# Projections phase: evacuation of the V units moved from VectorE to ScalarE, with the ring and x-transpose handshakes adapted

A Trainium2 kernel in raw Bass, reviewed for correctness before it was run.

## The reference

~~~python
import numpy as np
import jax
import jax.numpy as jnp
def _softmax(x, axis=-1):
    return jax.nn.softmax(x, axis=axis)
def _gelu(x):
    return jax.nn.gelu(x, approximate=True)
def _silu(x):
    return jax.nn.silu(x)
def _sigmoid(x):
    return jax.nn.sigmoid(x)
def _layernorm(x, axis=-1, eps=1e-05):
    m = jnp.mean(x, axis=axis, keepdims=True)
    v = jnp.var(x, axis=axis, keepdims=True)
    return (x - m) / jnp.sqrt(v + eps)
def _scatter_add(tgt, idx, src, axis=0):
    return tgt.at[idx].add(src)
def _segment_sum(src, seg, n):
    return jax.ops.segment_sum(src, seg, n)
kernel_name = 'mk_seq_preln_d1_jaxref_r2_9c740d'
def setup_inputs(seed: int=0):
    np.random.seed(seed)
    _w = jnp.asarray
    def _L0_attn_setup():
        import jax, jax.numpy as jnp
        import numpy as np
        D_MODEL, N_HEADS = (512, 16)
        D_H = D_MODEL // N_HEADS
        D_HR = D_H // 2
        D_LATENT = 128
        THETA = 10000.0
        def rope(x, theta=THETA):
            S, d = (x.shape[-2], x.shape[-1])
            inv = theta ** (-jnp.arange(0, d, 2, dtype=jnp.float32) / d)
            ang = jnp.arange(S, dtype=jnp.float32)[:, None] * inv
            cos, sin = (jnp.cos(ang), jnp.sin(ang))
            x1, x2 = (x[..., 0::2], x[..., 1::2])
            r1 = x1 * cos - x2 * sin
            r2 = x1 * sin + x2 * cos
            return jnp.stack([r1, r2], axis=-1).reshape(x.shape)
        key = jax.random.key(seed)
        ks = jax.random.split(key, 9)
        s = lambda fan_in: 1.0 / np.sqrt(fan_in)
        return {'x': jax.random.normal(ks[0], (4, 1024, D_MODEL), jnp.float32), 'W_DQ': jax.random.normal(ks[1], (D_MODEL, D_LATENT), jnp.float32) * s(D_MODEL), 'W_UQ': jax.random.normal(ks[2], (D_LATENT, N_HEADS * D_H), jnp.float32) * s(D_LATENT), 'W_QR': jax.random.normal(ks[3], (D_LATENT, N_HEADS * D_HR), jnp.float32) * s(D_LATENT), 'W_DKV': jax.random.normal(ks[4], (D_MODEL, D_LATENT), jnp.float32) * s(D_MODEL), 'W_UK': jax.random.normal(ks[5], (D_LATENT, N_HEADS * D_H), jnp.float32) * s(D_LATENT), 'W_UV': jax.random.normal(ks[6], (D_LATENT, N_HEADS * D_H), jnp.float32) * s(D_LATENT), 'W_KR': jax.random.normal(ks[7], (D_MODEL, D_HR), jnp.float32) * s(D_MODEL), 'W_O': jax.random.normal(ks[8], (N_HEADS * D_H, D_MODEL), jnp.float32) * s(N_HEADS * D_H)}
    _L0_attn_in = _L0_attn_setup()
    def _L0_ffn_setup():
        import jax, jax.numpy as jnp
        import numpy as np
        BLOCK = 16
        _GRID = jnp.array([0.0, 0.5, 1.0, 1.5, 2.0, 3.0, 4.0, 6.0], dtype=jnp.float32)
        _MID = jnp.array([0.25, 0.75, 1.25, 1.75, 2.5, 3.5, 5.0], dtype=jnp.float32)
        def fp4_quant_dequant(x):
            shape = x.shape
            xb = x.reshape(shape[:-1] + (shape[-1] // BLOCK, BLOCK))
            scale = jnp.max(jnp.abs(xb), axis=-1, keepdims=True) / 6.0
            scale = jnp.maximum(scale, jnp.float32(1e-12))
            xn = xb / scale
            idx = jnp.searchsorted(_MID, jnp.abs(xn))
            q = _GRID[idx] * jnp.sign(xn) * scale
            return q.reshape(shape)
        def fp4_linear(x, w):
            xq = fp4_quant_dequant(x)
            wq = fp4_quant_dequant(w)
            return jnp.einsum('bsk,nk->bsn', xq, wq)
        key = jax.random.key(seed)
        k1, k2, k3, k4 = jax.random.split(key, 4)
        H, I = (512, 1408)
        x = jax.random.normal(k1, (4, 2048, H), dtype=jnp.float32)
        w_gate = jax.random.normal(k2, (I, H), dtype=jnp.float32) * 0.02
        w_up = jax.random.normal(k3, (I, H), dtype=jnp.float32) * 0.02
        w_down = jax.random.normal(k4, (H, I), dtype=jnp.float32) * 0.02
        return {'x': x, 'w_gate': w_gate, 'w_up': w_up, 'w_down': w_down}
    _L0_ffn_in = _L0_ffn_setup()
    _d = {'L0_attn_x': _L0_attn_in['x'], 'L0_attn_W_DQ': _L0_attn_in['W_DQ'], 'L0_attn_W_UQ': _L0_attn_in['W_UQ'], 'L0_attn_W_QR': _L0_attn_in['W_QR'], 'L0_attn_W_DKV': _L0_attn_in['W_DKV'], 'L0_attn_W_UK': _L0_attn_in['W_UK'], 'L0_attn_W_UV': _L0_attn_in['W_UV'], 'L0_attn_W_KR': _L0_attn_in['W_KR'], 'L0_attn_W_O': _L0_attn_in['W_O'], 'L0_ffn_w_gate': _L0_ffn_in['w_gate'], 'L0_ffn_w_up': _L0_ffn_in['w_up'], 'L0_ffn_w_down': _L0_ffn_in['w_down']}
    _x0 = _d['L0_attn_x']
    _d['L0_attn_x'] = jax.random.normal(jax.random.fold_in(jax.random.key(seed), 1), (8, 1024, 512), dtype=_x0.dtype)
    del _x0
    return _d
def reference(L0_attn_x, L0_attn_W_DQ, L0_attn_W_UQ, L0_attn_W_QR, L0_attn_W_DKV, L0_attn_W_UK, L0_attn_W_UV, L0_attn_W_KR, L0_attn_W_O, L0_ffn_w_gate, L0_ffn_w_up, L0_ffn_w_down):
    def _L0_attn_ref(x, W_DQ, W_UQ, W_QR, W_DKV, W_UK, W_UV, W_KR, W_O):
        import jax, jax.numpy as jnp
        import numpy as np
        D_MODEL, N_HEADS = (512, 16)
        D_H = D_MODEL // N_HEADS
        D_HR = D_H // 2
        D_LATENT = 128
        THETA = 10000.0
        def rope(x, theta=THETA):
            S, d = (x.shape[-2], x.shape[-1])
            inv = theta ** (-jnp.arange(0, d, 2, dtype=jnp.float32) / d)
            ang = jnp.arange(S, dtype=jnp.float32)[:, None] * inv
            cos, sin = (jnp.cos(ang), jnp.sin(ang))
            x1, x2 = (x[..., 0::2], x[..., 1::2])
            r1 = x1 * cos - x2 * sin
            r2 = x1 * sin + x2 * cos
            return jnp.stack([r1, r2], axis=-1).reshape(x.shape)
        B, S, _ = x.shape
        d_qk = D_H + D_HR
        c_q = x @ W_DQ
        Qc = (c_q @ W_UQ).reshape(B, S, N_HEADS, D_H).transpose(0, 2, 1, 3)
        Qr = (c_q @ W_QR).reshape(B, S, N_HEADS, D_HR).transpose(0, 2, 1, 3)
        Qr = rope(Qr)
        c_kv = x @ W_DKV
        Kc = (c_kv @ W_UK).reshape(B, S, N_HEADS, D_H).transpose(0, 2, 1, 3)
        Kr = rope((x @ W_KR)[:, None, :, :])
        Kr = jnp.broadcast_to(Kr, (B, N_HEADS, S, D_HR))
        V = (c_kv @ W_UV).reshape(B, S, N_HEADS, D_H).transpose(0, 2, 1, 3)
        Q = jnp.concatenate([Qc, Qr], axis=-1)
        K = jnp.concatenate([Kc, Kr], axis=-1)
        scores = jnp.einsum('bhqd,bhkd->bhqk', Q, K)
        scores = jnp.clip(scores, -80.0, 80.0)
        causal = jnp.tril(jnp.ones((S, S), dtype=bool))
        scores = jnp.where(causal, scores, -jnp.inf)
        weights = jax.nn.softmax(scores / jnp.sqrt(jnp.float32(d_qk)), axis=-1)
        attn = jnp.einsum('bhqk,bhkd->bhqd', weights, V)
        attn = attn.transpose(0, 2, 1, 3).reshape(B, S, N_HEADS * D_H)
        return attn @ W_O
    def _L0_ffn_ref(x, w_gate, w_up, w_down):
        import jax, jax.numpy as jnp
        import numpy as np
        BLOCK = 16
        _GRID = jnp.array([0.0, 0.5, 1.0, 1.5, 2.0, 3.0, 4.0, 6.0], dtype=jnp.float32)
        _MID = jnp.array([0.25, 0.75, 1.25, 1.75, 2.5, 3.5, 5.0], dtype=jnp.float32)
        def fp4_quant_dequant(x):
            shape = x.shape
            xb = x.reshape(shape[:-1] + (shape[-1] // BLOCK, BLOCK))
            scale = jnp.max(jnp.abs(xb), axis=-1, keepdims=True) / 6.0
            scale = jnp.maximum(scale, jnp.float32(1e-12))
            xn = xb / scale
            idx = jnp.searchsorted(_MID, jnp.abs(xn))
            q = _GRID[idx] * jnp.sign(xn) * scale
            return q.reshape(shape)
        def fp4_linear(x, w):
            xq = fp4_quant_dequant(x)
            wq = fp4_quant_dequant(w)
            return jnp.einsum('bsk,nk->bsn', xq, wq)
        gate = fp4_linear(x, w_gate)
        y = fp4_linear(x, w_up)
        h = jax.nn.silu(gate) * y
        return fp4_linear(h, w_down)
    x = L0_attn_x
    x = x + _L0_attn_ref(_layernorm(x, axis=-1), L0_attn_W_DQ, L0_attn_W_UQ, L0_attn_W_QR, L0_attn_W_DKV, L0_attn_W_UK, L0_attn_W_UV, L0_attn_W_KR, L0_attn_W_O)
    x = x + _L0_ffn_ref(_layernorm(x, axis=-1), L0_ffn_w_gate, L0_ffn_w_up, L0_ffn_w_down)
    return x
_drawn_inputs = setup_inputs
def setup_inputs(seed=0):
    import zlib
    import numpy as np
    out = dict(_drawn_inputs(seed))
    spreads = {}
    factors = {}
    for name, (base, spread) in spreads.items():
        noise = np.random.default_rng([zlib.crc32(name.encode()), seed]).standard_normal(out[name].shape)
        drawn = base * np.exp(spread * noise) if base else spread * noise
        out[name] = jnp.asarray(drawn.astype(out[name].dtype))
    for name, factor in factors.items():
        out[name] = (out[name] * factor).astype(out[name].dtype)
    return out
~~~

## The kernel before

This version passed the check below.

Parts that the change does not touch are left out, as marked.

~~~python
from contextlib import ExitStack
import numpy as np
import concourse.bass as bass
from concourse import mybir
F32 = mybir.dt.float32
F32R = mybir.dt.float32r
I32 = mybir.dt.int32
ALU = mybir.AluOpType
ACT = mybir.ActivationFunctionType
AX_X = mybir.AxisListType.X
P = 128
BANK = 512
S = 1024
D = 512
HEADS, DH, DR = 16, 32, 16
LAT = 128
DC = D // P
NI = 4
GROUPS = HEADS // NI
F = 1408
FC = F // P
QB = 16
LN_EPS = 1e-5
CLIP = 80.0
SCALE = 1.0 / float(np.sqrt(np.float32(DH + DR)))
P_MAX = float(np.exp(CLIP * SCALE))
P_MIN = float(np.exp(-CLIP * SCALE))
def rope_tables():
    inv = np.power(np.float32(10000.0), -np.arange(0, DR, 2, dtype=np.float32) / np.float32(DR)).astype(np.float32)
    ang = np.arange(S, dtype=np.float32)[:, None] * inv
    cos, sin = np.cos(ang).T, np.sin(ang).T
    c = np.repeat(cos, 2, axis=0)
    s = np.repeat(sin, 2, axis=0)
    s[0::2] *= -1.0
    return np.ascontiguousarray(np.stack([np.tile(c, (P // DR, 1)), np.tile(s, (P // DR, 1))]).astype(np.float32))
def own(eng, sem, count):
    eng.wait_ge(sem, count)
MAGIC = float(2 ** 22)
TIES = float(1.0 - 2.0 ** -23)
MIN_SCALE = float(np.float32(1e-12))
SIXTH = float(np.float32(1.0) / np.float32(6.0))
EXPONENT, TOP_MANTISSA = 0x7F800000, 0x00400000
SCALES_STEPS, ROUND_STEPS = 4, 3
def blocks_of(ap):
    return ap.rearrange("p (n e) -> p n e", e=QB)
def spread(scales, n):
    return scales.unsqueeze(2).to_broadcast([P, n, QB])
def fp4_scales(dve, x, amax, scale, inv, sem, base):
    dve.tensor_reduce(amax, blocks_of(x), AX_X, ALU.max, apply_absolute_value=True).then_inc(sem, 1)
    own(dve, sem, base + 1)
    dve.tensor_scalar(scale, amax, SIXTH * MAGIC, MIN_SCALE * MAGIC, ALU.mult, ALU.max).then_inc(sem, 1)
    own(dve, sem, base + 2)
    dve.reciprocal(inv, scale).then_inc(sem, 1)
    own(dve, sem, base + 3)
    dve.tensor_scalar(inv, inv, TIES, None, ALU.mult).then_inc(sem, 1)
def fp4_round(dve, y, big, tmp, sem, base):
    bits = big.bitcast(I32)
    dve.tensor_scalar(bits, bits, EXPONENT, TOP_MANTISSA, ALU.bitwise_and, ALU.bitwise_or).then_inc(sem, 1)
    own(dve, sem, base + 1)
    dve.scalar_tensor_tensor(out=tmp, in0=big, scalar=1.5, in1=y, op0=ALU.max, op1=ALU.add).then_inc(sem, 1)
    own(dve, sem, base + 2)
    dve.scalar_tensor_tensor(out=y, in0=big, scalar=1.5, in1=tmp, op0=ALU.max, op1=ALU.subtract,
                             reverse1=True).then_inc(sem, 1)
RING1 = 4
UNITS1 = ["C", "KR", "X0", "X1", "K0", "K1", "Q0", "Q1", "R0", "R1", "V0", "V1"]
UNITS1_LAST = [u for u in UNITS1 if u[0] != "X"]
HI1 = ["C", "X0", "X1", "K0", "K1", "Q0", "Q1"]
STORES1 = 14 * 16
def projections(nc, t, B):
    with ExitStack() as ctx:
        def sb(name, shape, dt=F32):
            return ctx.enter_context(nc.sbuf_tensor("sb_" + name, shape, dt))
        def sem(name):
            return ctx.enter_context(nc.semaphore(name))
        O_LAT, O_KR, O_UQ, O_UK, O_UV, O_QR = 0, 1024, 1536, 2048, 2560, 3072
        NW = O_QR + 512
        ring = [ctx.enter_context(nc.psum_tensor(f"p1_ring{i}", [P, 2, BANK], F32)) for i in range(RING1)]
        w_hi = sb("w_hi", [P, NW], F32R)
        w_lo = sb("w_lo", [P, NW], F32R)
        kr_raw = sb("kr_raw", [P, DC, DR])
        ident = sb("ident", [P, P])
        xin = sb("xin", [P, 2, 2, D])
        xhat = sb("xhat", [P, 2, 2, D])
        stats = sb("stats", [P, 4, 6])
        moments = sb("moments", [P, 4, 2])
        vareps = sb("vareps", [P, 4])
        rstd = sb("rstd", [P, 4])
        mhalf = sb("mhalf", [P, 4])
        xt_hi = sb("xt_hi", [P, DC, BANK], F32R)
        xt_lo = sb("xt_lo", [P, DC, BANK], F32R)
        c_hi = sb("c_hi", [P, 2, BANK], F32R)
        c_lo = sb("c_lo", [P, 2, BANK], F32R)
        cos_sin = sb("cos_sin", [P, 2, S])
        turned = sb("turned", [P, 3, 2, BANK])
        kq_out = sb("kq_out", [P, 2, 2, 2, 4, BANK])
        r_out = sb("r_out", [P, 2, 2, 2, BANK])
        kr_out = sb("kr_out", [P, 2, 2, BANK])
        v_out = sb("v_out", [P, 2, 4, BANK])
        w_raw = v_out.rearrange("p a b c -> p (a b c)")[:, 0:NW]
        s_w = sem("w_loaded")
        s_kr = sem("kr_dup")
        s_whi = sem("w_hi_done")
        s_wlo = sem("w_lo_done")
        s_id = sem("consts_loaded")
        x_loaded = [sem(f"x_loaded{u}") for u in range(2)]
        xin_free = sem("xin_free")
        s_stat = sem("stats_done")
        stats_seen = sem("p1_stats_seen")
        s_rstd = sem("rstd_done")
        s_xhat = sem("xhat_done")
        ps_ready = sem("p1_ps_ready")
        ps_free = sem("p1_ps_free")
        act_hi = sem("act_hi")
        rope_sum = sem("rope_sum")
        rope_hi = sem("rope_hi")
        rope_lo = sem("rope_lo")
        stored = [sem(f"stored{h}") for h in range(2)]
        x_v = t["x"].rearrange("b (h u s p) d -> b h u p s d", h=2, u=2, p=P)
        kq_v = t["kq"].rearrange("k s (b m i) p t -> k s b (i p) m t", m=GROUPS, i=NI)
        rq_v = t["rq"].rearrange("s (b m i) r t -> s b (i r) m t", m=2, i=8)
        v_v = t["v"].rearrange("(b g) (t p) d -> b t p g d", g=GROUPS, p=P)
        def unit(n, pos):
            return n * len(UNITS1) + (2 + pos)
        def units_of(last):
            return UNITS1_LAST if last else UNITS1
        def slot(units, u):
            return (2 + units.index(u)) % RING1
        def blocks(eng, body):
            if B > 1:
                with eng.Fori(0, B - 1, 1) as b:
                    for half in range(2):
                        body(b * 2 + half, b, half, False)
            body(2 * B - 2, B - 1, 0, False)
            body(2 * B - 1, B - 1, 1, True)
        def is_last(b):
            return isinstance(b, int) and b == B - 1
        block = ctx.enter_context(nc.Block())
        @block.sync
        def _(sp):
            def load_x(b, half):
                for u in range(2):
                    sp.dma_start(xin[:, u], x_v[b, half, u]).then_inc(x_loaded[u], 16)
            def chunks(w):
                return w.rearrange("(c p) n -> p c n", p=P)
            lat = w_raw[:, O_LAT:O_KR].rearrange("p (c k n) -> p c k n", c=DC, k=2)
            sp.dma_start(lat[:, :, 0, :], chunks(t["W_DQ"])).then_inc(s_w, 16)
            sp.dma_start(lat[:, :, 1, :], chunks(t["W_DKV"])).then_inc(s_w, 16)
            sp.dma_start(kr_raw[:], chunks(t["W_KR"])).then_inc(s_w, 16)
            sp.dma_start(w_raw[:, O_UQ:O_UK], t["W_UQ"]).then_inc(s_w, 16)
            sp.dma_start(w_raw[:, O_UK:O_UV], t["W_UK"]).then_inc(s_w, 16)
            sp.dma_start(w_raw[:, O_UV:O_QR], t["W_UV"]).then_inc(s_w, 16)
            sp.dma_start(w_raw[:, O_QR:O_QR + 256], t["W_QR"]).then_inc(s_w, 16)
            sp.dma_start(ident[:], t["ident"]).then_inc(s_id, 16)
            sp.dma_start(cos_sin[:], t["rope"].rearrange("k p t -> p k t")).then_inc(s_id, 16)
            load_x(0, 0)
            sp.wait_ge(xin_free, 2)
            load_x(0, 1)
            def body(n, b, half, last):
# ... lines 159 to 164 left out
                for s in range(2):
                    for copy in range(2):
                        sp.dma_start(t["kr"][s, b * 2 + copy, :, cols],
                                     kr_out[0:DR, half, s, :]).then_inc(stored[half], 16)
                for k, name in enumerate(("K1", "Q1")):
                    sp.wait_ge(ps_free, unit(n, units.index(name)) + RING1 + 1)
                    for s in range(2):
                        sp.dma_start(kq_v[k, s, b, :, :, cols], kq_out[:, half, k, s]).then_inc(stored[half], 16)
                sp.wait_ge(rope_lo, n * 3 + 3 + 3)
                for s in range(2):
                    sp.dma_start(rq_v[s, b, :, :, cols], r_out[:, half, s]).then_inc(stored[half], 16)
                sp.wait_ge(ps_free, unit(n, units.index("V1")) + RING1 + 1)
                for j in range(4):
                    sp.dma_start(v_v[b, half * 4 + j],
                                 v_out[:, half, j].rearrange("p (g d) -> p g d", g=GROUPS)).then_inc(stored[half], 16)
            blocks(sp, body)
            for h in range(2):
                sp.wait_ge(stored[h], STORES1 * (B + 1))
        @block.gpsimd
        def _(pool):
            pool.memset(mhalf[:], -0.5).then_inc(s_rstd, 1)
            pool.sem_inc(rope_lo, 3)
            pool.wait_ge(s_rstd, 1)
            def inverse_deviation(m):
# ... lines 189 to 191 left out
            def body(n, b, half, last):
# ... lines 193 to 195 left out
                for k, name in enumerate(("KR", "R0", "R1")):
                    if name == "KR":
                        tu = turned[0:DR, k]
                        lo = kr_out[0:DR, half, 1, :]
                        hi = kr_out[0:DR, half, 0, :]
                    else:
                        tu = turned[:, k]
                        lo = r_out[:, half, 1, k - 1, :]
                        hi = r_out[:, half, 0, k - 1, :]
                    pool.wait_ge(ps_free, unit(n, units.index(name)) + RING1 + 1)
                    pool.tensor_tensor(tu[:, 0, :], tu[:, 0, :], tu[:, 1, :], ALU.add).then_inc(rope_sum, 1)
                    pool.wait_ge(rope_hi, n * 3 + k + 1)
                    pool.tensor_tensor(lo, tu[:, 0, :], hi, ALU.subtract).then_inc(rope_lo, 1)
            blocks(pool, body)
        @block.scalar
        def _(act):
            act.wait_ge(s_kr, 7)
            act.copy(w_hi[:], w_raw).then_inc(s_whi, 1)
            def round_x(u, number, ring_slot):
                act.wait_ge(ps_ready, number + 1)
                src = ring[ring_slot][:].rearrange("p s (c q) -> p s c q", c=DC)
                dst = xt_hi[:, :, u * 256:(u + 1) * 256].rearrange("p c (s q) -> p s c q", s=2)
                for s in range(2):
                    i = act.copy(dst[:, s], src[:, s])
                i.then_inc(act_hi, 1)
            for u in range(2):
                round_x(u, u, u)
            def body(n, b, half, last):
                units = units_of(last)
                act.wait_ge(stored[half], b * STORES1 + STORES1)
                for name in units:
                    number = unit(n, units.index(name))
                    ps = ring[slot(units, name)]
                    if name == "C":
                        act.wait_ge(ps_ready, number + 1)
                        act.copy(c_hi[:], ps[:]).then_inc(act_hi, 1)
                    elif name[0] == "X":
                        round_x(int(name[1]), number, slot(units, name))
                    elif name[0] in "KQ" and name != "KR":
                        k, m = "KQ".index(name[0]), int(name[1])
                        act.wait_ge(ps_ready, number + 1)
                        act.copy(kq_out[:, half, k, 0, 2 * m:2 * m + 2, :].bitcast(F32R), ps[:]).then_inc(act_hi, 1)
                    if name in ("K1", "R1", "V1"):
                        k = ("K1", "R1", "V1").index(name)
                        src = turned[0:DR, 0, 0, :] if k == 0 else turned[:, k, 0, :]
                        dst = kr_out[0:DR, half, 0, :] if k == 0 else r_out[:, half, 0, k - 1, :]
                        act.wait_ge(rope_sum, n * 3 + k + 1)
                        act.copy(dst.bitcast(F32R), src).then_inc(rope_hi, 1)
            blocks(act, body)
        @block.vector
        def _(dve):
            dve.sem_inc(ps_free, RING1)
            dve.sem_inc(stored[0], STORES1)
            dve.sem_inc(stored[1], STORES1)
            dve.wait_ge(s_w, 7 * 16)
            krw = w_raw[:, O_KR:O_UQ].rearrange("p (c n) -> p c n", c=DC)
            dve.memset(krw[:, :, 64:128], 0.0).then_inc(s_kr, 1)
            dve.tensor_copy(krw[:, :, 0:16], kr_raw[:]).then_inc(s_kr, 1)
            dve.memset(krw[:, :, 16:32], 0.0).then_inc(s_kr, 1)
            for parity in range(2):
                dve.tensor_copy(krw[:, :, 32 + parity:48:2], kr_raw[:, :, 1 - parity:DR:2]).then_inc(s_kr, 1)
            dve.memset(krw[:, :, 48:64], 0.0).then_inc(s_kr, 1)
            qr = w_raw[:, O_QR:O_QR + 256].rearrange("p (n e) -> p n e", e=2)
            qs = w_raw[:, O_QR + 256:NW].rearrange("p (n e) -> p n e", e=2)
            dve.tensor_copy(qs[:, :, 0], qr[:, :, 1])
            dve.tensor_copy(qs[:, :, 1], qr[:, :, 0]).then_inc(s_kr, 1)
            dve.wait_ge(s_whi, 1)
            dve.tensor_tensor(w_lo[:], w_raw, w_hi[:].bitcast(F32), ALU.subtract).then_inc(s_wlo, 1)
            dve.wait_ge(s_wlo, 1)
            def row_stats(m):
                for u in range(2):
                    dve.wait_ge(x_loaded[u], m * 16 + 16)
                    for s in range(2):
                        dve.bn_stats(stats[:, 2 * u + s, :], xin[:, u, s, :]).then_inc(s_stat, 1)
                own(dve, s_stat, m * 9 + 4)
                dve.sem_inc(stats_seen, 1)
                for j in range(4):
                    dve.bn_aggr(moments[:, j, :], stats[:, j, :]).then_inc(s_stat, 1)
                own(dve, s_stat, m * 9 + 8)
                dve.tensor_scalar(vareps[:], moments[:, :, 1], LN_EPS, None, ALU.add).then_inc(s_stat, 1)
            def normalise(m):
                dve.wait_ge(s_rstd, m + 2)
                for u in range(2):
                    for s in range(2):
                        j = 2 * u + s
                        i = dve.tensor_scalar(xhat[:, u, s, :], xin[:, u, s, :], moments[:, j, 0:1], rstd[:, j:j + 1],
                                              ALU.subtract, ALU.mult)
                        if s == 1:
                            i.then_inc(xin_free, 1)
            def rest_of_x(u, number, where, hi_count):
                dve.wait_ge(act_hi, hi_count)
                src = ring[where][:].rearrange("p s (c q) -> p s c q", c=DC)
                dst = xt_lo[:, :, u * 256:(u + 1) * 256].rearrange("p c (s q) -> p s c q", s=2)
                hi = xt_hi[:, :, u * 256:(u + 1) * 256].rearrange("p c (s q) -> p s c q", s=2)
                for s in range(2):
                    i = dve.tensor_tensor(dst[:, s], src[:, s], hi[:, s].bitcast(F32), ALU.subtract)
                i.then_inc(ps_free, 1)
            row_stats(0)
            normalise(0)
            for u in range(2):
                rest_of_x(u, u, u, u + 1)
            def body(n, b, half, last):
                units = units_of(last)
                his = [u for u in HI1 if u in units]
                if not last:
                    row_stats(n + 1)
                dve.wait_ge(stored[half], b * STORES1 + STORES1)
                for name in units:
                    number = unit(n, units.index(name))
                    ps = ring[slot(units, name)]
                    if name in HI1:
                        hi_count = n * len(HI1) + (2 + his.index(name) + 1)
                    if name == "C":
                        dve.wait_ge(act_hi, hi_count)
                        dve.tensor_tensor(c_lo[:], ps[:], c_hi[:].bitcast(F32), ALU.subtract).then_inc(ps_free, 1)
                        if not last:
                            normalise(n + 1)
                    elif name in ("KR", "R0", "R1"):
                        k = ("KR", "R0", "R1").index(name)
                        pos = slice(half * BANK, (half + 1) * BANK)
                        dve.wait_ge(ps_ready, number + 1)
                        dve.wait_ge(rope_lo, n * 3 + k + 1)
                        if name == "KR":
                            dve.tensor_tensor(turned[0:DR, 0, 0, :], ps[0:DR, 0, :], cos_sin[0:DR, 0, pos], ALU.mult)
                            dve.tensor_tensor(turned[0:DR, 0, 1, :], ps[32:32 + DR, 0, :], cos_sin[32:32 + DR, 1, pos],
                                              ALU.mult).then_inc(ps_free, 1)
                        else:
                            dve.tensor_tensor(turned[:, k, 0, :], ps[:, 0, :], cos_sin[:, 0, pos], ALU.mult)
                            dve.tensor_tensor(turned[:, k, 1, :], ps[:, 1, :], cos_sin[:, 1, pos],
                                              ALU.mult).then_inc(ps_free, 1)
                    elif name[0] == "X":
                        rest_of_x(int(name[1]), number, slot(units, name), hi_count)
                    elif name[0] == "V":
                        m = int(name[1])
                        dve.wait_ge(ps_ready, number + 1)
                        dve.tensor_copy(v_out[:, half, 2 * m:2 * m + 2, :], ps[:]).then_inc(ps_free, 1)
                    else:
                        k, m = "KQ".index(name[0]), int(name[1])
                        dve.wait_ge(act_hi, hi_count)
                        pair = slice(2 * m, 2 * m + 2)
                        dve.tensor_tensor(kq_out[:, half, k, 1, pair, :], ps[:], kq_out[:, half, k, 0, pair, :],
                                          ALU.subtract).then_inc(ps_free, 1)
            dve.wait_ge(s_id, 32)
            blocks(dve, body)
        @block.tensor
        def _(pe):
            pe.wait_ge(s_id, 32)
            def transposes(m, u, number, where):
                pe.wait_ge(xin_free, m * 2 + u + 1)
                pe.wait_ge(ps_free, number + 1)
                for s in range(2):
                    for c in range(DC):
                        i = pe.transpose(ring[where][:, s, c * P:(c + 1) * P], xhat[:, u, s, c * P:(c + 1) * P], ident[:])
                i.then_inc(ps_ready, 1)
            for u in range(2):
                transposes(0, u, u, u)
            def three(out, pairs):
                for j, (w, m) in enumerate(pairs):
                    for q, (a, c) in enumerate(((w[0], m[0]), (w[0], m[1]), (w[1], m[0]))):
                        i = pe.matmul(out, a, c, start=(j == 0 and q == 0), stop=(j == len(pairs) - 1 and q == 2))
                return i
            def w(off):
                return (w_hi[:, off:off + P], w_lo[:, off:off + P])
            def body(n, b, half, last):
                units = units_of(last)
                his = [u for u in HI1 if u in units]
                for name in units:
                    number = unit(n, units.index(name))
                    ps = ring[slot(units, name)]
                    if name[0] == "X":
                        transposes(n + 1, int(name[1]), number, slot(units, name))
                        continue
                    pe.wait_ge(ps_free, number + 1)
                    xt = [(xt_hi[:, c, :], xt_lo[:, c, :]) for c in range(DC)]
                    cq, ckv = ((c_hi[:, k, :], c_lo[:, k, :]) for k in range(2))
                    if name == "C":
                        pe.wait_ge(ps_free, unit(n, -1) + RING1 + 1)
                        for k in range(2):
                            i = three(ps[:, k, :], [(w(O_LAT + (2 * c + k) * P), xt[c]) for c in range(DC)])
                    elif name == "KR":
                        i = three(ps[:, 0, :], [(w(O_KR + c * P), xt[c]) for c in range(DC)])
                    elif name[0] in "KQ":
                        if name == "K0":
                            pe.wait_ge(ps_free, unit(n, units.index("C")) + RING1 + 1)
                        off, c = (O_UK, ckv) if name[0] == "K" else (O_UQ, cq)
                        for s in range(2):
                            i = three(ps[:, s, :], [(w(off + (2 * int(name[1]) + s) * P), c)])
                    elif name[0] == "R":
                        for k in range(2):
                            i = three(ps[:, k, :], [(w(O_QR + 256 * k + int(name[1]) * P), cq)])
                    else:
                        for s in range(2):
                            tok = slice((2 * int(name[1]) + s) * P, (2 * int(name[1]) + s + 1) * P)
                            i = three(ps[:, s, :], [((ckv[0][:, tok], ckv[1][:, tok]),
                                                     (w_hi[:, O_UV:O_QR], w_lo[:, O_UV:O_QR]))])
                    i.then_inc(ps_ready, 1)
            pe.wait_ge(s_wlo, 1)
            blocks(pe, body)
RING2 = 3
PROBS = 4
HALF = S // BANK
STEPS = [(half, j, max(0, P * (j - 4 * half))) for half in range(HALF) for j in range(4 * half + 4)]
NS = len(STEPS)
LOADS2 = 21 * 16
RECIPS = 4
def attention(nc, t, B):
    with ExitStack() as ctx:
        def sb(name, shape, dt=F32):
            return ctx.enter_context(nc.sbuf_tensor("sb_" + name, shape, dt))
        def sem(name):
            return ctx.enter_context(nc.semaphore(name))
        scores = [ctx.enter_context(nc.psum_tensor(f"scores{i}", [P, 2, BANK], F32)) for i in range(RING2)]
        ps_o = ctx.enter_context(nc.psum_tensor("ps_o", [P, BANK], F32))
        ps_d = ctx.enter_context(nc.psum_tensor("ps_d", [P, BANK], F32))
        kpack = [sb(f"kpack{s}", [P, NI, S], F32R) for s in range(2)]
        qpack = [sb(f"qpack{s}", [P, NI, S], F32R) for s in range(2)]
        q_rest = [sb(f"q_rest{s}", [P, S], F32R) for s in range(2)]
        k_rest = [sb(f"k_rest{s}", [P, NI, S], F32R) for s in range(2)]
# ... lines 414 to 419 left out
        WP = t["w_all"].shape[-1]
# ... lines 421 to 534 left out
        def _(act):
            act.sem_inc(sc_free, RING2)
            act.sem_inc(od_free, 1)
            for h in range(HALF):
                act.sem_inc(at_stored[h], 16)
            for h in range(2):
                act.sem_inc(w_stored[h], 16)
            def exponentials(it2, s, k):
                number = step_no(it2, s, k)
# ... lines 544 to 550 left out
            def copy_out(it2, s, half):
                act.wait_ge(pv_done, step_no(it2, s, NS if half else 4) + PROBS)
                act.wait_ge(at_stored[half], it2 * 32 + (s * 16 + 16))
                act.copy(o_sb[:, half, :], ps_o[:])
                act.copy(d_sb[:, half, :], ps_d[:]).then_inc(od_free, 1)
            exponentials(0, 0, 0)
            def body(it2, s, first, last):
                for k in range(NS):
                    if k + 1 < NS:
                        exponentials(it2, s, k + 1)
                    elif not last:
                        exponentials(*following(it2, s), 0)
                    if k == 6:
# ... lines 564 to 569 left out
        def _(dve):
# ... lines 571 to 598 left out
            def body(it2, s, first, last):
# ... lines 600 to 606 left out
                for k in range(NS):
                    if k in (0, 1) and not first:
                        then = after(before, 1)
                    elif k in (4, 5):
                        then = after((it2, s), 0)
                    else:
                        then = lambda: None
                    if k + 1 < NS:
                        clip(it2, s, k + 1, then)
                    elif not last:
                        clip(*following(it2, s), 0, then)
                    piece_no = it2 * 2 + s
# ... lines 619 to 631 left out
        def _(pe):
            pe.sem_inc(pv_done, PROBS)
            pe.wait_ge(s_cst, 3)
            def score(it2, s, k, pair):
# ... lines 636 to 680 left out
TILES = S // P
UNROLL3 = 4
SLICES = [(0, 512), (512, 1024), (1024, F)]
HT_CHUNKS = [(0, 8), (8, FC)]
X_STEPS = 1 + SCALES_STEPS + 1 + ROUND_STEPS + 1
def feed_forward(nc, t, B):
    with ExitStack() as ctx:
        def sb(name, shape, dt=F32):
            return ctx.enter_context(nc.sbuf_tensor("sb_" + name, shape, dt))
        def sem(name):
            return ctx.enter_context(nc.semaphore(name))
        ring = [ctx.enter_context(nc.psum_tensor(f"p3_ring{i}", [P, 2, BANK], F32)) for i in range(RING3)]
# ... lines 693 to 699 left out
        with ExitStack() as prep:
            def psem(name):
                return prep.enter_context(nc.semaphore(name))
# ... lines 703 to 744 left out
            def _(act):
                act.wait_ge(s_wo, 16)
                act.copy(wo_hi[:], x1[:]).then_inc(s_wo_hi, 1)
                for n, job in enumerate(jobs):
                    act.wait_ge(turned, n + 1)
                    act.copy(split_at(job)[0], ring[n % 4][:, 0, 0:job[3]].rearrange("p (c q) -> p c q", q=P)).then_inc(hi, 1)
            @block.vector
            def _(dve):
# ... lines 753 to 779 left out
        at_rest = sem("at_rest")
        ps_ready = sem("p3_ps_ready")
        ps_free = sem("p3_ps_free")
        ln_steps = sem("ln_steps")
# ... lines 784 to 797 left out
        def flags(q, r):
            return (isinstance(q, int) and q * UNROLL3 + r == 0,
                    isinstance(q, int) and q * UNROLL3 + r == tiles - 1)
        def exists(q, r):
            return not isinstance(q, int) or 0 <= q * UNROLL3 + r < tiles
        def place(q, r, name):
            i = q * UNROLL3 + r if isinstance(q, int) else None
            if i == -1:
                return UNITS3_BEFORE.index(name)
# ... lines 807 to 833 left out
        def _(sp):
# ... lines 835 to 839 left out
            def store(b, j):
                q, r = b * HALF + j // UNROLL3, j % UNROLL3
                sp.wait_ge(ps_free, number(q, r + 1, "DN") + RING3 + 1)
                sp.sem_inc(result_seen, 1)
                b, j = (b - 1, j + TILES) if j < 0 else (b, j)
                sp.dma_start(out_v[b, j], x1[:, r % 4, :]).then_inc(stored[r % 4], 16)
# ... lines 846 to 869 left out
        def _(pool):
            pool.memset(mhalf[:], -0.5).then_inc(s_rstd, 1)
            pool.wait_ge(s_rstd, 1)
            for i in range(4):
                pool.sem_inc(stored[i], 16)
            def rest_of_attention(q, r):
                pool.wait_ge(at_rounded, count(q, r, 1, 1))
# ... lines 877 to 906 left out
        def _(act):
            def round_attention(q, r):
                act.wait_ge(in_loaded[r % 2], count(q, r // 2 * 2, 16, 32))
                if exists(q, r - 1):
                    act.wait_ge(ps_ready, number(q, r - 2, "WO") + 1)
                act.copy(at_hi[:], at_in[:, r % 2]).then_inc(at_rounded, 1)
            def magic_x(q, r):
                act.wait_ge(x_chain, count(q, r, X_STEPS, 1 + SCALES_STEPS + 1))
# ... lines 915 to 921 left out
            def silu_of(q, r, s):
                a, b = SLICES[s]
                act.wait_ge(ps_ready, number(q, r, f"G{s}") + 1)
                if not (flags(q, r)[0] and s < 2):
                    before = number(q, r, "G0") if s == 2 else number(q, r - 1, f"G{s + 1}")
# ... lines 927 to 929 left out
            def round_x(q, r, it):
                act.wait_ge(ps_ready, number(*it, "XT") + 1)
                act.copy(xt_hi[:], ring[where(*it, "XT")][:, 0, :].rearrange("p (c q) -> p c q", c=DC)).then_inc(x_hi, 1)
            def round_hidden(q, r, j):
                a, b = HT_CHUNKS[j]
                name = f"HT{j}"
                act.wait_ge(ps_ready, number(q, r, name) + 1)
                src = ring[where(q, r, name)][:].rearrange("p s (c q) -> p (s c) q", q=P)
                act.copy(ht_hi[:, a:b], src[:, 0:b - a]).then_inc(ht_rounded, 1)
            round_attention(0, 0)
            magic_x(0, 0)
# ... lines 941 to 963 left out
        def _(dve):
            dve.sem_inc(ps_free, RING3)
            def read_out(q, r, name):
                dve.wait_ge(ps_ready, number(q, r, name) + 1)
                return ring[where(q, r, name)]
            def residual(q, r, it):
# ... lines 970 to 973 left out
                dve.tensor_tensor(x, ps[:, 0, :], x_in[:, r % 2, :], ALU.add).then_inc(ps_free, 1)
                own(dve, ps_free, number(*it, "WO") + RING3 + 1)
                dve.bn_stats(stats[:], x).then_inc(ln_steps, 1)
                own(dve, ln_steps, count(q, r, 3, 1))
                dve.sem_inc(stats_seen, 1)
                dve.bn_aggr(moments[:], stats[:]).then_inc(ln_steps, 1)
                own(dve, ln_steps, count(q, r, 3, 2))
                dve.tensor_scalar(vareps[:], moments[:, 1:2], LN_EPS, None, ALU.add).then_inc(ln_steps, 1)
            def x_to_y(q, r):
                n = count(q, r, X_STEPS)
                dve.wait_ge(s_rstd, count(q, r, 1, 2))
                dve.tensor_scalar(xq[:], x1[:, r % 4, :], moments[:, 0:1], rstd[:], ALU.subtract,
                                  ALU.mult).then_inc(x_chain, 1)
                own(dve, x_chain, n + 1)
                fp4_scales(dve, xq[:], x_amax[:], x_scale[:], x_inv[:], x_chain, n + 1)
                own(dve, x_chain, n + 1 + SCALES_STEPS)
                x = blocks_of(xq[:])
                dve.tensor_tensor(x, x, spread(x_inv[:], D // QB), ALU.mult).then_inc(x_chain, 1)
            def x_to_q(q, r):
                n = count(q, r, X_STEPS, 2 + SCALES_STEPS)
                dve.wait_ge(x_magic, count(q, r, 1, 1))
                fp4_round(dve, xq[:], x_big[:], tmp[:], x_chain, n)
                own(dve, x_chain, n + ROUND_STEPS)
                x = blocks_of(xq[:])
                dve.tensor_tensor(x, x, spread(x_scale[:], D // QB), ALU.mult).then_inc(x_chain, 1)
# ... lines 999 to 1002 left out
            def hidden(q, r, s):
# ... lines 1004 to 1006 left out
                dve.tensor_tensor(h[:, a:b], ps[:, 1, 0:b - a], silu[:, h_slot(r, s), 0:b - a],
                                  ALU.mult).then_inc(ps_free, 1)
                own(dve, ps_free, number(q, r, f"G{s}") + RING3 + 1)
                n = slice(a // QB, b // QB)
                fp4_scales(dve, h[:, a:b], h_amax[:, n], h_scale[:, n], h_inv[:, n], h_scaled,
# ... lines 1012 to 1058 left out
        def _(pe):
# ... lines 1060 to 1062 left out
            PASSES = ((0, 0), (0, 1), (1, 0))
            def project(q, r, it):
# ... lines 1065 to 1067 left out
                for g in range(GROUPS):
                    for a, b in PASSES:
                        i = pe.matmul(ps[:, 0, :], at[a][:, g, :], wo[b][:, g, :], start=(g == 0 and a == b == 0),
                                      stop=(g == GROUPS - 1 and a == 1))
                i.then_inc(ps_ready, 1)
            def gate_up(q, r, s):
                a0, b0 = SLICES[s]
# ... lines 1075 to 1078 left out
                for c in range(DC):
                    for a, b in PASSES:
                        for m in range(2):
                            i = pe.matmul(ps[:, m, 0:b0 - a0], xt[a][:, c, :], wg[b][:, m, c, a0:b0],
                                          start=(c == 0 and a == b == 0), stop=(c == DC - 1 and a == 1))
                i.then_inc(ps_ready, 1)
            def turn_x(q, r, it):
                ps = start(*it, "XT")
                pe.wait_ge(x_chain, count(q, r, X_STEPS, X_STEPS))
                for c in range(DC):
                    i = pe.transpose(ps[:, 0, c * P:(c + 1) * P], xq[:, c * P:(c + 1) * P], ident[:])
                i.then_inc(ps_ready, 1)
            def turn_hidden(q, r, j):
                a, b = HT_CHUNKS[j]
                ps = start(q, r, f"HT{j}")
                pe.wait_ge(h_q, count(q, r - 1, 3, 2 + j))
                for c in range(a, b):
                    e = c - a
                    i = pe.transpose(ps[:, e // 4, (e % 4) * P:(e % 4 + 1) * P], h[:, c * P:(c + 1) * P], ident[:])
                i.then_inc(ps_ready, 1)
            def down(q, r):
                ps = start(q, r + 1, "DN")
                pe.wait_ge(ps_free, number(q, r + 1, "HT1") + RING3 + 1)
                ht, wd = (ht_hi, ht_lo), (wd_hi, wd_lo)
                for c in range(FC):
                    for a, b in PASSES:
                        i = pe.matmul(ps[:, 0, :], ht[a][:, c, :], wd[b][:, c, :], start=(c == 0 and a == b == 0),
                                      stop=(c == FC - 1 and a == 1))
                i.then_inc(ps_ready, 1)
            project(0, 0, (0, -1))
            turn_x(0, 0, (0, -1))
# ... lines 1110 to 1125 left out
def latent_attention_block(nc, x, w_dq, w_uq, w_qr, w_dkv, w_uk, w_uv, w_kr, w_o, w_all, ident, rope, out):
    B = x.shape[0]
    def scratch(name, shape):
        return nc.dram_tensor(name, shape, F32, kind="Internal").ap()
# ... lines 1130 to 1137 left out
_INS = ["L0_attn_x", "L0_attn_W_DQ", "L0_attn_W_UQ", "L0_attn_W_QR", "L0_attn_W_DKV", "L0_attn_W_UK",
        "L0_attn_W_UV", "L0_attn_W_KR", "L0_attn_W_O"]
_FFN = ["L0_ffn_w_gate", "L0_ffn_w_up", "L0_ffn_w_down"]
def kernel(**inputs):
# ... lines 1142 to 1152 left out
    args = [nc.dram_tensor(name, a.shape, _mybir.dt.from_np(a.dtype), kind="ExternalInput").ap()
            for name, a in arrays.items()]
    out = nc.dram_tensor("out_0_dram", inputs["L0_attn_x"].shape, F32, kind="ExternalOutput").ap()
# ... lines 1156 to 1159 left out
~~~

## The change

The change relieves VectorE in the projections phase by letting ScalarE copy the V0 and V1 PSUM results into `v_out`. VectorE waits for that copy through `act_hi` and then returns the ring slot through `ps_free`, so all slot numbering stays as it was. A new semaphore `xt_done` tells TensorE that the next transposed x is complete, so unit C need not wait until the previous trip's V1 slot is empty.

~~~diff
--- before.py
+++ after.py
@@ -63,9 +63,9 @@
                              reverse1=True).then_inc(sem, 1)
 RING1 = 4
 UNITS1 = ["C", "KR", "X0", "X1", "K0", "K1", "Q0", "Q1", "R0", "R1", "V0", "V1"]
 UNITS1_LAST = [u for u in UNITS1 if u[0] != "X"]
-HI1 = ["C", "X0", "X1", "K0", "K1", "Q0", "Q1"]
+HI1 = ["C", "X0", "X1", "K0", "K1", "Q0", "Q1", "V0", "V1"]
 STORES1 = 14 * 16
 def projections(nc, t, B):
     with ExitStack() as ctx:
         def sb(name, shape, dt=F32):
@@ -110,8 +110,9 @@
         s_xhat = sem("xhat_done")
         ps_ready = sem("p1_ps_ready")
         ps_free = sem("p1_ps_free")
         act_hi = sem("act_hi")
+        xt_done = sem("xt_done")
         rope_sum = sem("rope_sum")
         rope_hi = sem("rope_hi")
         rope_lo = sem("rope_lo")
         stored = [sem(f"stored{h}") for h in range(2)]
@@ -234,8 +235,12 @@
                     elif name[0] in "KQ" and name != "KR":
                         k, m = "KQ".index(name[0]), int(name[1])
                         act.wait_ge(ps_ready, number + 1)
                         act.copy(kq_out[:, half, k, 0, 2 * m:2 * m + 2, :].bitcast(F32R), ps[:]).then_inc(act_hi, 1)
+                    elif name[0] == "V":
+                        m = int(name[1])
+                        act.wait_ge(ps_ready, number + 1)
+                        act.copy(v_out[:, half, 2 * m:2 * m + 2, :], ps[:]).then_inc(act_hi, 1)
                     if name in ("K1", "R1", "V1"):
                         k = ("K1", "R1", "V1").index(name)
                         src = turned[0:DR, 0, 0, :] if k == 0 else turned[:, k, 0, :]
                         dst = kr_out[0:DR, half, 0, :] if k == 0 else r_out[:, half, 0, k - 1, :]
@@ -289,8 +294,11 @@
                 hi = xt_hi[:, :, u * 256:(u + 1) * 256].rearrange("p c (s q) -> p s c q", s=2)
                 for s in range(2):
                     i = dve.tensor_tensor(dst[:, s], src[:, s], hi[:, s].bitcast(F32), ALU.subtract)
                 i.then_inc(ps_free, 1)
+                if u == 1:
+                    own(dve, ps_free, number + RING1 + 1)
+                    dve.sem_inc(xt_done, 1)
             row_stats(0)
             normalise(0)
             for u in range(2):
                 rest_of_x(u, u, u, u + 1)
@@ -325,11 +333,10 @@
                                               ALU.mult).then_inc(ps_free, 1)
                     elif name[0] == "X":
                         rest_of_x(int(name[1]), number, slot(units, name), hi_count)
                     elif name[0] == "V":
-                        m = int(name[1])
-                        dve.wait_ge(ps_ready, number + 1)
-                        dve.tensor_copy(v_out[:, half, 2 * m:2 * m + 2, :], ps[:]).then_inc(ps_free, 1)
+                        dve.wait_ge(act_hi, hi_count)
+                        dve.sem_inc(ps_free, 1)
                     else:
                         k, m = "KQ".index(name[0]), int(name[1])
                         dve.wait_ge(act_hi, hi_count)
                         pair = slice(2 * m, 2 * m + 2)
@@ -368,9 +375,9 @@
                     pe.wait_ge(ps_free, number + 1)
                     xt = [(xt_hi[:, c, :], xt_lo[:, c, :]) for c in range(DC)]
                     cq, ckv = ((c_hi[:, k, :], c_lo[:, k, :]) for k in range(2))
                     if name == "C":
-                        pe.wait_ge(ps_free, unit(n, -1) + RING1 + 1)
+                        pe.wait_ge(xt_done, n + 1)
                         for k in range(2):
                             i = three(ps[:, k, :], [(w(O_LAT + (2 * c + k) * P), xt[c]) for c in range(DC)])
                     elif name == "KR":
                         i = three(ps[:, 0, :], [(w(O_KR + c * P), xt[c]) for c in range(DC)])
~~~

## The check

The check is the build for the chip, then a run in the instruction-level simulator with its race detector on. The run must end, and the outputs must be finite and agree with the reference within bounds. The ways it can end:

A. it passes
B. a data race: two accesses to the same memory (SBUF, PSUM or DRAM) that nothing orders, a PSUM bank conflict among them
C. a semaphore race: a wait that different increments can meet, or an increment or clear that is not ordered with a wait and can change what the wait sees
D. deadlock or hang: instructions wait on each other for ever, whether the build finds the cycle, the simulator stops, or the run times out
E. NaN or inf turns up in an output or on the way
F. wrong values: finite, but they differ from the reference by more than the check allows
G. a read of memory that was never written or still holds another tile's data, or an access out of bounds
H. the build refuses the kernel: no space, an operand or instruction that the hardware rules do not allow, or a check of the builder such as low-precision accumulation
I. the chip stops the program with an error

## The review, before the run

**Counts on `act_hi`.** ScalarE now increments it 2 times in the prologue and 9 times per full trip (C, X0, X1, K0, K1, Q0, Q1, V0, V1). `HI1` has 9 names and `hi_count` is `n * 9 + 2 + index + 1`. The last trip drops X0 and X1 through `his`, which gives 7. All agree.

**`xt_done`.** There is one increment in the prologue (u == 1) and one per non-last trip, so `xt_done >= n + 1` matches. `own(dve, ps_free, number + RING1 + 1)` stands before the `sem_inc`, so the `xt_lo` write has completed. The `xt_hi` write is covered through `act_hi`. In the prologue the wait is for 6 = 4 + 2, which is right.

**`v_out` and its alias `w_raw`.** ScalarE now overwrites bytes that VectorE read for `w_lo`. ScalarE waits for `ps_ready` of V0, and TensorE passed `pe.wait_ge(s_wlo, 1)` before any body, so this is ordered. Reuse against the stores is covered by ScalarE's own `act.wait_ge(stored[half], ...)`; 14 stores of 16 match `STORES1`. SP's wait for V1 needs every increment through V1 and reaches ScalarE's copy through `act_hi`.

**`c_hi`, `c_lo`.** C of the next trip signals `ps_ready` after V1's matmuls on the same in-order engine, so neither can be overwritten early.

**Deadlock.** ScalarE copies V1 before it waits for R1's `rope_sum`. VectorE's V waits need only that copy. No cycle was found.

**Shapes and numerics.** The copy is fp32 to fp32, two banks per instruction, the same size as the K and Q copies. Values are unchanged.

**`ps_free`, the least trusted place.** Until now, after the initial credit, every increment hung on a VectorE datapath instruction, so increments arrived in unit order. The V branch is now:

`dve.wait_ge(act_hi, hi_count)`
`dve.sem_inc(ps_free, 1)`

This increment is a sequencer action. The Trainium skill's page "PSUM — Partial Sum Buffer" says the sequencer waits only for earlier instructions to be dispatched, not completed. The wait before it proves that ScalarE finished V0. It does not prove that VectorE finished the preceding unit, R1, whose second `tensor_tensor` carries `.then_inc(ps_free, 1)`.

Does anything else order R1 before V0's ScalarE copy? TensorE's V0 waits for the unit four earlier, which is Q0. ScalarE's extra step at `R1` waits for `rope_sum >= n * 3 + 2`, which is R0's sum. R0 is therefore ordered, but R1 is not. R1's sum is awaited only after V1's copy.

Numbers for n = 0: R0 is unit 10, R1 is 11, V0 is 12 and V1 is 13. After R0, `ps_free` is 4 + 11 = 15. Either R1's completion or V0's `sem_inc` can make it 16. Two waits stand at 16:

- GpSimd for R1: `unit(n, units.index(name)) + RING1 + 1` = 16. It then adds `turned[:, 2]` in place, which VectorE may still be writing.
- TensorE for KR of n = 1, unit 15: `ps_free >= number + 1` = 16. KR uses slot 3, and so does R1 (11 % 4 = 3), so KR may overwrite a bank that R1 still reads. The removed wait on V1's count at unit C required all increments through V1, so it also held KR back. `xt_done` does not.

R1 on VectorE is two 512-column fp32 reads from PSUM, over a microsecond in total, so the window is real if VectorE lags. Even if timing is kind, the wait at 16 has two unordered increments that can meet it. The same holds on every trip; in the last trip only the GpSimd wait remains.

The other `sem_inc` calls visible on VectorE either come first or stand behind an `own`; this one has no `own` for R1. The direct finding is an ambiguous semaphore wait, with the data races on `turned` and ring slot 3 as its consequence. It passes only if the checker treats `sem_inc` as following earlier datapath completions.

A 18%, B 13%, C 62%, D 2%, E 1%, F 2%, G 1%, H 1%, I 0%.

Forecast: C

## The result

The version failed with a semaphore race.

~~~text
SemaphoreRace: DVE (I-779) increments semaphore 113:p1_ps_free from 16 to 17 and is not ordered after Pool (I-370)'s wait for it >= 16, which can be met by DVE (I-775) (incremented it to 16) and also by this update: on hardware the wait may pass after either.
~~~

## The repair

A later version passed the same check. Against the failing version:

~~~diff
--- before.py
+++ after.py
@@ -329,18 +329,19 @@
                                               ALU.mult).then_inc(ps_free, 1)
                         else:
                             dve.tensor_tensor(turned[:, k, 0, :], ps[:, 0, :], cos_sin[:, 0, pos], ALU.mult)
                             dve.tensor_tensor(turned[:, k, 1, :], ps[:, 1, :], cos_sin[:, 1, pos],
                                               ALU.mult).then_inc(ps_free, 1)
                     elif name[0] == "X":
                         rest_of_x(int(name[1]), number, slot(units, name), hi_count)
                     elif name[0] == "V":
                         dve.wait_ge(act_hi, hi_count)
+                        own(dve, ps_free, number + RING1)
                         dve.sem_inc(ps_free, 1)
                     else:
                         k, m = "KQ".index(name[0]), int(name[1])
                         dve.wait_ge(act_hi, hi_count)
                         pair = slice(2 * m, 2 * m + 2)
                         dve.tensor_tensor(kq_out[:, half, k, 1, pair, :], ps[:], kq_out[:, half, k, 0, pair, :],
                                           ALU.subtract).then_inc(ps_free, 1)
             dve.wait_ge(s_id, 32)
             blocks(dve, body)
~~~

## Why

**The fault.** In the changed V branch on VectorE, the increment that returns the ring slot no longer hangs on a datapath instruction:

`dve.wait_ge(act_hi, hi_count)`
`dve.sem_inc(ps_free, 1)`

The wait proves that ScalarE copied the V unit. It says nothing about the VectorE unit just before it. For V0 that unit is R1, whose second `tensor_tensor` carries `.then_inc(ps_free, 1)`. The sequencer can perform the `sem_inc` once R1's instructions have been dispatched, so program order alone does not put R1's increment first.

**The arithmetic.** In the first trip (n = 0) R0, R1 and V0 are units 10, 11 and 12. `ps_free` starts at `RING1` = 4, and unit u brings it to u + 5 if increments land in order.

- R0 brings it to 15, R1 to 16 and V0 to 17.
- GpSimd's R1 wait is `unit(n, units.index(name)) + RING1 + 1` = 11 + 5 = 16.

By these counts I-775 is R1's increment to 16, I-779 is V0's `sem_inc` from 16 to 17, and I-370 is GpSimd's R1 wait. With the count at 15, either increment could produce 16, which is what the message says. In the run they landed in the intended order, since I-775 made 16. The detector objects that nothing enforces this.

**No indirect order.** ScalarE's V0 copy comes after its wait for `rope_sum` at `n * 3 + k + 1` with k = 1, which is R0's sum. TensorE's V0 waits for `ps_free` at 13, which is Q0. Neither depends on R1. R1's sum is awaited only after V1's copy.

In the version before, the V increment was attached to `dve.tensor_copy(v_out[...], ps[:])`, a later datapath instruction on the same engine, and that passed.

**The repair.** One line is added:

`own(dve, ps_free, number + RING1)`

For V0 this waits for 12 + 4 = 16. Before the `sem_inc` only units up to R1 can have contributed, so 16 now means that R1 has completed. V0's credit then only takes the count from 16 to 17, and the wait for 16 does not need it. This is a cure: it adds the missing order between R1's completion and V0's credit, where a change to GpSimd's wait alone would have left TensorE's KR wait open. For V1 the line waits for 17, which V0's own `sem_inc` supplies, so it adds little there.

**What was not at fault.** The repair diff leaves `HI1`, ScalarE's V copy and `xt_done` as they were, and the later version passed. The check therefore found no fault in replacing C's wait on `ps_free` once V0's credit was ordered. That removed wait stood at 13 + 5 = 18 for n = 1 and would also have held back the next KR. With `xt_done` in its place, TensorE's KR wait at 15 + 1 = 16 lies open to the same ambiguity. After the repair 16 is safe there too.

**Not settled.** The message names only GpSimd's wait. Whether the detector would also have reported TensorE's KR wait is not run. The instruction numbers are tied to units by counting, not by a listing.

## On a chip

Nothing in the code would order the two on a chip: the Trainium skill's page "PSUM — Partial Sum Buffer" says that a sequencer action waits only for earlier engine instructions to be dispatched, so GpSimd could add `turned[:, 2]` in place before VectorE has finished it, and KR of the next trip could overwrite ring slot 3 while R1 is read. It would probably be rare, because ScalarE's V0 copy follows R0's sum and V0's matmuls follow R1's, which gives R1 a head start; that is reasoned from the code, and no chip run is shown.

## The review in hindsight

The forecast was right in letter, place and value. The deciding step was to ask what the wait before the `sem_inc` proves: "It does not prove that VectorE finished the preceding unit, R1". The review then listed the paths that might have ordered R1 indirectly, found that they reach only R0 and Q0, and counted the two increments that could make 16 against GpSimd's wait. The tool named that wait with those values.

One statement was right as a condition but left open how likely the lag is: "so the window is real if VectorE lags". The review had found that ScalarE's V0 copy comes after R0's sum, and the code has TensorE compute V0 after R1. Both give R1 a head start, which the review did not weigh. The lack of order holds either way, but the practical window is probably narrow. In the run `ps_free` went to 16 by R1 first.

## What to carry to other kernels

When work moves off an engine and its semaphore increment stays behind as a bare `sem_inc`, that increment loses its place behind the engine's earlier datapath instructions. Check whether the wait before it covers the completion of every earlier unit that increments the same semaphore, and not only the unit whose work moved. If it does not, wait for the count that the preceding unit leaves before adding the credit, and check that no later increment can help to make that count. Then list every wait at that count and every increment that could reach it.
